# A change to a kernel

A Trainium2 kernel in raw Bass. Each change is traced through the code before it is run; then its result is given, and at the end why.

## The inputs

From the reference program:

~~~python
kernel_name = 'mk_flamingo_gated_d2_seqx_r4_7be636'
~~~

The reference program's inputs, by name, type and shape:

~~~text
x: float32 [16, 112, 256]
ctx_1024: float32 [16, 375, 256]
mask_BxS2_ik0: int32 [16, 375]
g_xattn: float32 [2]
g_ffn: float32 [2]
L0_xattn_ln_t_g: float32 [256]
L0_xattn_ln_t_b: float32 [256]
L0_xattn_ln_a_g: float32 [256]
L0_xattn_ln_a_b: float32 [256]
L0_xattn_Wq: float32 [256, 256]
L0_xattn_bq: float32 [256]
L0_xattn_Wk: float32 [256, 256]
L0_xattn_bk: float32 [256]
L0_xattn_Wv: float32 [256, 256]
L0_xattn_bv: float32 [256]
L0_xattn_ln_p_g: float32 [256]
L0_xattn_ln_p_b: float32 [256]
L0_ffn_router_DE: float32 [256, 8]
L0_ffn_w1_eDF: float32 [8, 256, 704]
L0_ffn_w3_eDF: float32 [8, 256, 704]
L0_ffn_w2_eFD: float32 [8, 704, 256]
L0_ffn_ws1_DF: float32 [256, 704]
L0_ffn_ws3_DF: float32 [256, 704]
L0_ffn_ws2_FD: float32 [704, 256]
L1_xattn_w1_w: float32 [256, 256]
L1_xattn_w1_b: float32 [256]
L1_xattn_w2_w: float32 [256, 512]
L1_xattn_w2_b: float32 [256]
L1_ffn_Wr: float32 [256, 8]
L1_ffn_rb: float32 [8]
L1_ffn_W1: float32 [8, 256, 512]
L1_ffn_W2: float32 [8, 512, 256]
L1_ffn_W3: float32 [8, 256, 512]
L1_ffn_Ws1: float32 [256, 512]
L1_ffn_Ws2: float32 [512, 256]
L1_ffn_Ws3: float32 [256, 512]
~~~

## The kernel

This version passes the check below. Parts that the changes do not touch are left out, as marked.

~~~python
from contextlib import ExitStack
import concourse.bass as bass
from concourse import mybir
F32 = mybir.dt.float32
I32 = mybir.dt.int32
ACT = mybir.ActivationFunctionType
ALU = mybir.AluOpType
AX_X = mybir.AxisListType.X
P = 128
NB, T, S, D = 16, 112, 375, 256
KD = D // P
SJ = 3
SR = S // SJ
SPLIT = 112
# ... lines 15 to 20 stand in the diff
EPS = 1e-5
BIG = 3.0e38
GT = 4
GN = GT * T
FIRST, LAST = -4, NB + 5
VECTORS, SMALL = 6, 11
class Layer:
    def __init__(self, n, F, K):
        self.n, self.F, self.K = n, F, K
        self.FC = -(-F // P)
        self.tiles = NB * T * K // P + E - 1
        self.halves = -(-F // 512)
        self.FH = F // self.halves
        self.early = NB // GT - n
        self.loop_hi = 4 + (self.tiles - 4) // 4 * 4
    def rows(self, c):
        return min(P, self.F - c * P)
LAYERS = (Layer(0, 704, 1), Layer(1, 512, 2))
class Arena:
    def __init__(self, *parts):
        self.parts = [[t, a, b] for t, a, b in parts]
    def take(self, *shape):
        n = 1
        for s in shape:
            n *= s
        for part in self.parts:
            t, a, b = part
            if a + n <= b:
                part[1] = a + n
                v = t[:, a:a + n]
                if len(shape) == 2:
                    v = v.rearrange("p (a b) -> p a b", a=shape[0])
                if len(shape) == 3:
                    v = v.rearrange("p (a b c) -> p a b c", a=shape[0], b=shape[1])
                if len(shape) == 4:
                    v = v.rearrange("p (a b c d) -> p a b c d", a=shape[0], b=shape[1], c=shape[2])
                return v
        raise ValueError("arena is full")
class Count:
    def __init__(self, sem, start=0):
        self.sem, self.start = sem, start
    def at(self, value):
        return value + self.start if self.start else value
class Steps:
    def __init__(self, count):
        self.sem, self.n, self.base = count.sem if count else None, 0, 0
# ... lines 67 to 79 left out
def tile_of(t, b):
    return t[0:T, bass.ds(b, 1), :].rearrange("p a d -> p (a d)")
def flamingo(nc, x, ctx, mask, g_xattn, g_ffn, ln_t_g, ln_t_b, ln_a_g, ln_a_b, Wq, bq, Wk, bk, Wv, bv, ln_p_g,
# ... lines 83 to 88 left out
    with stack:
# ... lines 90 to 96 left out
        xn_rows = [nc.dram_tensor(f"xn_rows{l.n}", [NB, T, D], F32, kind="Internal").ap() for l in LAYERS]
        WCOLS = LAYERS[0].F * 4 * E + LAYERS[0].FC * D * E
        W = sb("expert_weights", WCOLS)
        xs_t = sb("x_stream", NB * D)
        xnT_t = sb("xn_turned", KD * NB * T)
        R = sb("work", 7936)
        KT = sb("layer_constants", 1792)
        fixed = sb("fixed", 800)
        ints = sb("ints", 160, I32)
        ps = stack.enter_context(nc.psum_tensor("ps", [P, 8, 512], F32))
        xs = xs_t[:, :].rearrange("p (b d) -> p b d", b=NB)
        xnT = xnT_t[:, :].rearrange("p (k n) -> p k n", k=KD)
        def expert_views(l):
            n13 = E * 4 * l.F
            gu = W[:, 0:n13].rearrange("p (e m k f) -> p e m k f", e=E, m=2, k=KD)
            back = W[:, n13:n13 + E * l.FC * D].rearrange("p (e c d) -> p e c d", e=E, c=l.FC)
# ... lines 113 to 119 left out
        ones = f.take(P)
        before = f.take(T)
# ... lines 122 to 126 left out
        gates_raw, tanh_g = f.take(4), f.take(4)
# ... lines 128 to 143 left out
        def one_layer(kind, name, l):
            return Count(sem(f"{kind}{l.n}_{name}"))
# ... lines 146 to 149 left out
        A, B = [], []
        for l in LAYERS:
# ... lines 152 to 225 left out
            a.xnT_ready = both_layers("a_xnT_ready", l, NB)
# ... lines 227 to 229 left out
            a.raw_in = [one_layer("a", f"raw_in{u}", l) for u in range(4 if l.n == 0 else KV1)]
            a.rows_out0 = both_layers("a_rows_out0", l, 16 * NB // 2)
            a.rows_out1 = both_layers("a_rows_out1", l, 16 * NB // 2)
            A.append(a)
            m = Ffn()
            if l.n == 0:
# ... lines 236 to 248 stand in the diff
            m.tab = sar.take(NB * l.K, (2 - l.n) * l.tiles)
            m.oht = m.tab[:, :, 0:l.tiles] if l.n == 0 else sar.take(NB * l.K, l.tiles)
            early = m.ohc.rearrange("p n c -> p (n c)")
            (m.sel, m.eq, m.oh0, m.oh1, m.both, m.acc, m.acc2, m.tot, m.rank) = (
                early[:, j * NB * E:(j + 1) * NB * E].rearrange("p (b e) -> p b e", e=E) for j in range(9))
# ... lines 254 to 267 left out
            m.dest = sar.take(NB * l.K)
            m.rev_i, m.thr_i, m.tile_i, m.dest_i = (sar.take(n).bitcast(I32) for n in (E, 14, l.tiles, NB * l.K))
# ... lines 270 to 276 stand in the diff
                g4 = rar.take(4, D)
                m.g = [g4[:, u] for u in range(4)]
            m.gT = rar.take(2, KD, P)
            m.silu = rar.take(l.F)
            m.mid = rar.take(l.F)
            m.midT = rar.take(l.FC, P)
# ... lines 283 to 288 stand in the diff
            m.ranks_read = one_layer("f", "ranks_read", l)
            m.disp_pe = one_layer("f", "disp_pe", l)
            m.disp_ready = one_layer("f", "disp_ready", l)
            m.lk_ready = one_layer("f", "lk_ready", l)
            m.gate_ready = one_layer("f", "gate_ready", l)
            m.own_dve = one_layer("f", "own_dve", l)
            m.tab_ready = one_layer("f", "tab_ready", l)
            m.tab_done = one_layer("f", "tab_done", l)
            m.tab_read = one_layer("f", "tab_read", l)
            m.slots_ready = one_layer("f", "slots_ready", l)
            if l.n == 0:
                m.late_in = one_layer("f", "late_in", l)
                m.midT_d = one_layer("f", "midT_d", l)
# ... lines 302 to 343 left out
        def load_expert(eng, l, e4, s):
            g_w, u_w, b_w = expert_w[l.n]
            gu = W[:, 0:E * 4 * l.F].rearrange("p (q f) -> p q f", f=l.F)
            q = l.FC * D // 4
            back = W[:, E * 4 * l.F:E * (4 * l.F + l.FC * D)]
            for m_, w in ((0, g_w), (1, u_w)):
                src = w.rearrange("e d f -> (e d) f")[bass.ds(e4 * (D // 4), D), :].rearrange("(k p) f -> p k f", p=P)
                eng.dma_start(gu[:, bass.ds(e4 + 2 * m_, 2)], src).then_inc(s.sem, 16)
            full = l.F // P
            rows = b_w.rearrange("e f d -> (e f) d")
            eng.dma_start(back[:, bass.ds(e4 * q, full * D)].rearrange("p (c d) -> p c d", d=D),
                          rows[bass.ds(e4 * (l.F // 4), full * P), :].rearrange("(c p) d -> p c d", p=P)
                          ).then_inc(s.sem, 16)
            if full < l.FC:
                r = l.rows(full)
                eng.dma_start(back[0:r, bass.ds(e4 * q + full * D, D)], rows[bass.ds(e4 * (l.F // 4) + full * P, r), :]
                              ).then_inc(s.sem, 16)
        DMAS = [3 + (l.F % P > 0) for l in LAYERS]
        def attention_left(eng, l):
            a = A[l.n]
            eng.wait_ge(a.final_read.sem, a.final_read.at(NB))
            eng.wait_ge(a.logits_ready.sem, a.logits_ready.at(NB))
            eng.wait_ge(a.xnT_ready.sem, a.xnT_ready.at(NB))
            if l.n == 0:
                eng.wait_ge(a.x_done.sem, a.x_done.at(NB))
            eng.wait_ge(a.xb_ready.sem, a.xb_ready.at(NB))
            for s in (a.rows_out0, a.rows_out1):
                eng.wait_ge(s.sem, s.at(16 * NB // 2))
# ... lines 372 to 374 left out
        def run_tiles(eng, l, body, first):
            for i in range(first, l.tiles + 1):
                body(i, i % 4)
        def load_shared(eng, l):
            a, m = A[l.n], B[l.n]
            g_w, u_w, b_w = shared_w[l.n]
            if l.n == 0:
                eng.wait_ge(a.normed.sem, a.normed.at(NB))
            for k_, w in ((0, g_w), (1, u_w)):
                eng.dma_start(m.ws_gu[:, k_], w.rearrange("(k p) f -> p k f", p=P)).then_inc(m.shared_in.sem, 16)
            if l.n == 0:
# ... lines 386 to 394 stand in the diff
            a = a0 = A[0]
            def x_load(lo, hi):
                sp.dma_start(xs[0:T, lo:hi], x[lo:hi].rearrange("b t d -> t b d")).then_inc(x_in[hi.bit_length() - 2], 16)
            def ctx_load(l, b):
                if not has(b):
                    return
                a = A[l.n]
# ... lines 402 to 409 left out
                rows = ctx[b].rearrange("(p j) d -> p (j d)", j=SJ)
                flat = dst.rearrange("p j d -> p (j d)")
                sp.dma_start(flat[0:SPLIT], rows[0:SPLIT]).then_inc(landed.sem, 16)
                sp.dma_start(flat[SPLIT:SR], rows[SPLIT:SR]).then_inc(landed.sem, 16)
# ... lines 414 to 460 left out
            def experts(l):
# ... lines 462 to 466 left out
                sp.wait_ge(m.shared_done.sem, m.shared_done.at(l.early))
# ... lines 468 to 484 left out
            def back(j, u):
                if due(j - 3):
                    sp.wait_ge(m.fin_ready.sem, m.fin_ready.at(j - 3))
                src = yg[1][0:2 * NB * T, :].rearrange("(k n) d -> n k d", k=2)[bass.ds(j * T, T)]
                sp.dma_start(m.fin[0:T, u], src).then_inc(fin_in[u].sem, 16)
            def store(j, u):
                sp.wait_ge(m.fin_ready.sem, m.fin_ready.at(j + 1))
                sp.dma_start(out[bass.ds(j, 1)].rearrange("a t d -> t (a d)"), tile_of(xs, j)).then_inc(m.out_done.sem, 16)
# ... lines 493 to 502 left out
        def _(act):
# ... lines 504 to 506 left out
            def setup(l):
                a = A[l.n]
                if l.n == 0:
# ... lines 510 to 513 left out
                    nc.scalar.copy(a.WqT, ps[:, 0, :].rearrange("p (k d) -> p k d", k=KD)).then_inc(a.setup_act.sem, 1)
                    nc.scalar.copy(a.WkT, ps[:, 1, :].rearrange("p (k d) -> p k d", k=KD)).then_inc(a.setup_act.sem, 1)
# ... lines 516 to 526 left out
                    nc.scalar.copy(c0[0:T], ps[0:T, 3, 4:5]).then_inc(a.setup_act.sem, 1)
                    act.wait_ge(small_in, 16 * SMALL)
                    nc.scalar.activation(tanh_g, gates_raw, ACT.Tanh).then_inc(tanh_ready, 1)
                else:
                    act.wait_ge(a.setup_pe.sem, a.setup_pe.at(1))
                    nc.scalar.copy(a.w1T, ps[:, 0, :].rearrange("p (k d) -> p k d", k=KD)).then_inc(a.setup_act.sem, 1)
# ... lines 533 to 535 left out
            def attention(l):
                a = A[l.n]
                def body(i, u):
# ... lines 539 to 549 left out
                    if has(b):
# ... lines 551 to 553 left out
                        nc.scalar.copy(xnT[:, :, b * T:(b + 1) * T],
                                       ps[:, 2, KD * T:2 * KD * T].rearrange("p (k t) -> p k t", k=KD)
                                       ).then_inc(a.xnT_ready.sem, 1)
                    b, v = i + 2, (u + 2) % 4
                    if has(b):
                        if due(b - 1):
                            act.wait_ge(a.scores_done.sem, a.scores_done.at(b - 1))
                        nc.scalar.copy(a.kT[:, v % 2], ps[:, 0:KD, 0:S]).then_inc(a.kT_ready.sem, 1)
# ... lines 562 to 605 left out
                    if has(b):
                        act.wait_ge(a.router_done.sem, a.router_done.at(b + 1))
                        nc.scalar.activation(tile_of(logits, b), ps[0:T, 3, 264:264 + E], ACT.Copy,
                                             scale=1.0 if l.n == 0 else SCALE).then_inc(a.logits_ready.sem, 1)
                    b, v = i + 2, (u + 2) % 4
                    if has(b):
# ... lines 612 to 616 left out
                                                       scale=ga_c[:, k:k + 1] if l.n == 0 else 1.0)
                        if l.n == 0:
# ... lines 619 to 625 stand in the diff
                nc.scalar.activation(token_w[0:T].rearrange("p b k -> p k b")[:, 0:l.K], m.lw[0:T, 0:l.K], ACT.Sigmoid
                                     ).then_inc(m.gate_ready.sem, 1)
            def shared(l, late=False):
                a, m = A[l.n], B[l.n]
                def group(g):
                    for c in range(l.FC):
                        n = g * l.FC + c
                        r = l.rows(c)
# ... lines 634 to 653 stand in the diff
            def routed(l):
                m = B[l.n]
                C1 = 4
                def turn(i, u):
                    if has(i, l.tiles):
                        act.wait_ge(m.gturn_done.sem, m.gturn_done.at(i + 1))
                        nc.scalar.copy(m.gT[:, u % 2], ps[:, 4, 0:KD * P].rearrange("p (k t) -> p k t", k=KD)
# ... lines 661 to 686 left out
            act.wait_ge(B[0].rout_done.sem, B[0].rout_done.at(LAYERS[0].tiles))
# ... lines 688 to 694 left out
        def _(pe):
            mm = nc.tensor.matmul
# ... lines 697 to 754 left out
            def attention(l):
                a = A[l.n]
                def body(i, u):
                    b, v = i, u
                    if has(b):
# ... lines 760 to 762 left out
                        pe.wait_ge(a.kT_ready.sem, a.kT_ready.at(b + 1))
# ... lines 764 to 771 left out
                    if isinstance(i, int) and due(upto(i - 5, NB)):
                        pe.wait_ge(a.xnT_ready.sem, a.xnT_ready.at(upto(i - 5, NB)))
# ... lines 774 to 781 left out
                    if has(b):
# ... lines 783 to 791 left out
                        if due(b):
                            pe.wait_ge(a.kT_ready.sem, a.kT_ready.at(b))
# ... lines 794 to 825 left out
                    if has(b):
                        pe.wait_ge(a.xnT_ready.sem, a.xnT_ready.at(b + 1))
# ... lines 828 to 832 left out
                    if has(b):
# ... lines 834 to 844 left out
                        for h in range(KD):
                            for k in range(KD):
                                ins = mm(ps[:, 3, h * T:(h + 1) * T], w[:, k, h * P:(h + 1) * P], a.tT[:, k],
                                         start=(k == 0), stop=(k == KD - 1))
                        if l.n == 0:
                            for k in range(KD):
                                ins = mm(ps[0:T, 3, 256:257], a.tT[:, k], wqbk[:, k:k + 1], start=(k == 0),
# ... lines 852 to 854 left out
                    if has(b):
                        pe.wait_ge(a.probs_ready.sem, a.probs_ready.at(b + 1))
                        if due(b):
                            pe.wait_ge(a.pT_ready.sem, a.pT_ready.at(b))
                        for j in range(SJ):
# ... lines 860 to 872 stand in the diff
                n, cols = NB * l.K, (2 - l.n) * l.tiles
                for j in range(n):
                    ins = mm(ps[:, 2, 0:cols], m.ohc[0:T, j], m.tab[0:T, j], start=(j == 0), stop=(j == n - 1))
                ins.then_inc(m.tab_done.sem, 1)
            def shared(l, late=False):
                a, m = A[l.n], B[l.n]
                if late:
# ... lines 880 to 883 left out
                    pe.wait_ge(m.y_ready.sem, m.y_ready.at(l.tiles))
                else:
# ... lines 886 to 898 stand in the diff
                        ins = mm(ps[0:T, 4 + j, 0:D], m.midT_s[0:r, c, j * T:(j + 1) * T], m.ws_back[0:r, c],
                                 start=(c == 0), stop=(c == l.FC - 1))
                    if c == l.FC - 1:
                        ins.then_inc(m.shared_done.sem, 1)
                def group(g):
                    for c in range(l.FC):
                        n = g * l.FC + c
                        r = l.rows(c)
                        for half, up_bank, free, done in ((0, c % 2, m.silu_ready, m.gate_done),
                                                          (1, 2 + c % 2, m.mid_ready, m.up_done)):
                            if due(n - 1):
# ... lines 910 to 927 stand in the diff
                else:
                    group(NB // GT - 1)
            def routed(l):
                m = B[l.n]
                g_in = (m.g_in0, m.g_in1, m.g_in2, m.g_in3)
                pe.wait_ge(m.weights_in.sem, m.weights_in.at(16 * DMAS[l.n] * (E - 1 + l.n)))
                if l.n == 0:
                    pe.wait_ge(m.late_in.sem, m.late_in.at(16 * DMAS[0]))
                pe.wait_ge(m.shared_read.sem, m.shared_read.at(GT * l.early))
# ... lines 937 to 947 left out
                def body(i, u):
                    turn(i + 1, u + 1)
                    if has(i, l.tiles):
                        e = pe.value_load(tile_expert[0:1, bass.ds(i, 1)], min_val=0, max_val=E - 1)
                        pe.wait_ge(m.gT_ready.sem, m.gT_ready.at(i + 1))
                        for half, free, done in ((0, m.rsilu_ready, m.rgate_done), (1, m.rmid_ready, m.rup_done)):
                            for h in range(l.halves):
# ... lines 955 to 961 left out
                                ins.then_inc(done.sem, 1)
# ... lines 963 to 994 left out
        def _(dve):
# ... lines 996 to 1003 left out
            def weights_before(a):
# ... lines 1005 to 1007 left out
                v_.tensor_tensor(bq_c, bq_c, ps[:, 4, 0:2], ALU.add).then_inc(bias_own, 1)
                v_.tensor_tensor(bk_c, bk_c, ps[:, 4, 2:4], ALU.add).then_inc(bias_own, 1)
# ... lines 1010 to 1014 left out
            def weights_after(a):
# ... lines 1016 to 1018 left out
                v_.tensor_scalar(a.bp, a.bp, tanh_g[:, 0:1], None, ALU.mult).then_inc(a.setup_dve.sem, 1)
# ... lines 1020 to 1026 left out
            def attention(l):
# ... lines 1028 to 1031 left out
                def body(i, u):
# ... lines 1033 to 1039 left out
                    def newton(n):
# ... lines 1041 to 1048 left out
                        else:
                            v_.scalar_tensor_tensor(rstd[:, w1, :] if n == 5 else guess, newt, ROOT[n // 3][1], guess,
                                                    ALU.add, ALU.mult).then_inc(chain.sem, chain.one())
                    newton(0)
                    b, v = i, u
                    if has(b):
# ... lines 1055 to 1057 left out
                        else:
                            mask_in = (a.mask_in0, a.mask_in1)[v % 2]
                            dve.wait_ge(mask_in.sem, mask_in.at(16 * (b // 2 + 1) if isinstance(b, int)
# ... lines 1061 to 1064 left out
                            v_.tensor_tensor_reduce(a.probs[0:T], ps[0:T, 4, 0:S], a.mask_add[0:T, v % 2],
                                                    1.0, -BIG, ALU.add, ALU.max, smax[0:T]).then_inc(own.sem, own.one())
                    newton(1)
                    if has(b) and l.n == 0:
                        dve.wait_ge(own.sem, own.total())
                        v_.scalar_tensor_tensor(smax[0:T], smax[0:T], cq[0:T, v:v + 1], cq[0:T, v:v + 1],
                                                ALU.add, ALU.subtract).then_inc(own.sem, own.one())
# ... lines 1072 to 1077 left out
                    if has(b) and l.n == 1:
                        y_in = a.y_in[b % YR]
                        dve.wait_ge(y_in.sem, y_in.at(16 * (b // YR + 1)))
                        v_.scalar_tensor_tensor(tile_of(xs, b), a.y[0:T, b % YR], tanh_g[0:T, 2:3],
                                                tile_of(xs, b), ALU.mult, ALU.add).then_inc(a.x2_done.sem, 1)
# ... lines 1083 to 1089 left out
                    if has(b):
# ... lines 1091 to 1095 left out
                        v_.bn_stats(bn[0:T, 5], tile_of(xs, b)).then_inc(own.sem, own.one())
# ... lines 1097 to 1118 left out
                    if has(b) and l.n == 0:
# ... lines 1120 to 1123 left out
                        v_.scalar_tensor_tensor(tile_of(xs, b), a.cross[0:T, w1], rstd[0:T, w1, 3:4], tile_of(xs, b),
                                                ALU.mult, ALU.add).then_inc(a.x_done.sem, 1)
# ... lines 1126 to 1140 left out
                    if has(i - 3):
# ... lines 1142 to 1144 left out
                        v_.bn_stats(bn[0:T, 4], tile_of(xs, i - 3)).then_inc(own.sem, own.one())
# ... lines 1146 to 1153 left out
                    if l.n == 0:
                        v_.tensor_scalar(uvar[:, 0:5], mv[:, w, 0:5, 1], EPS, None, ALU.add
                                         ).then_inc(own.sem, own.one())
                        v_.tensor_scalar(uvar[:, 5:6], mv[:, w, 5:6, 1], 1.0 + EPS, EPS * EPS, ALU.mult,
                                         ALU.add).then_inc(own.sem, own.one())
                    else:
                        v_.tensor_scalar(uvar, mv[:, w, :, 1], EPS, None, ALU.add).then_inc(own.sem, own.one())
                    dve.wait_ge(own.sem, own.total())
                    v_.tensor_scalar(guess.bitcast(I32), uvar.bitcast(I32), -0.5, float(0x5f1ffff9), ALU.mult,
                                     ALU.add).then_inc(chain.sem, chain.one())
                def final(b, v):
                    dve.wait_ge(a.final_done.sem, a.final_done.at(b + 1))
                    dve.wait_ge(own.sem, own.total())
                    if l.n == 0:
                        if due(b - 1):
                            dve.wait_ge(a.x_done.sem, a.x_done.at(b - 1))
                        v_.scalar_tensor_tensor(a.cross[0:T, v % 2], ps[0:T, 7, 0:D], rinv[0:T, v:v + 1],
                                                a.vbias[0:T], ALU.mult, ALU.add).then_inc(a.final_read.sem, 1)
                    else:
# ... lines 1173 to 1176 left out
                        v_.scalar_tensor_tensor(tile_of(xs, b), ps[0:T, 7, 0:D], rinv[0:T, v:v + 1],
                                                tile_of(xs, b), ALU.mult, ALU.add).then_inc(a.final_read.sem, 1)
                def tail(i, u):
                    b = i + 2
                    if l.n == 1 and has(b):
                        dve.wait_ge(a.xpart_done.sem, a.xpart_done.at(b + 1))
                        dve.wait_ge(a.xb_ready.sem, a.xb_ready.at(b + 1))
# ... lines 1184 to 1189 stand in the diff
                dve.wait_ge(m.iota_done.sem, m.iota_done.at(6))
                attention_left(dve, l)
# ... lines 1192 to 1198 left out
                (v_.tensor_tensor(m.sel[0:T], logits[0:T], over_b(rb_bc[0:T]), ALU.add) if l.n else
                v_.tensor_copy(m.sel[0:T], logits[0:T])).then_inc(own.sem, own.one())
                dve.wait_ge(own.sem, own.total())
                for k in range(l.K):
                    oh = (m.oh0, m.oh1)[k]
                    v_.tensor_reduce(m.mx[0:T], m.sel[0:T], AX_X, ALU.max).then_inc(own.sem, own.one())
# ... lines 1205 to 1219 left out
                    v_.tensor_reduce(m.lk[0:T, k], m.acc[0:T], AX_X, ALU.add).then_inc(own.sem, own.one())
# ... lines 1221 to 1224 left out
                else:
                    v_.tensor_tensor(m.both[0:T], m.oh0[0:T], m.oh1[0:T], ALU.add).then_inc(m.disp_sel.sem, 1)
# ... lines 1227 to 1230 left out
                v_.tensor_copy(m.dest[0:T], m.dest_i[0:T]).then_inc(own.sem, own.one())
                v_.tensor_copy(m.padf, m.pad_i).then_inc(own.sem, own.one())
# ... lines 1233 to 1241 stand in the diff
                dve.wait_ge(own.sem, own.total())
                src, dst = m.acc, m.acc2
                d = 1
                while d < NB:
                    v_.tensor_copy(dst[0:T, 0:d], src[0:T, 0:d]).then_inc(own.sem, own.one())
                    v_.tensor_tensor(dst[0:T, d:NB], src[0:T, d:NB], src[0:T, 0:NB - d], ALU.add
                                       ).then_inc(own.sem, own.one())
# ... lines 1249 to 1254 stand in the diff
                dve.wait_ge(own.sem, own.total())
                v_.tensor_reduce(m.ntile[0:T], m.cmp[0:T], AX_X, ALU.add).then_inc(own.sem, own.one())
# ... lines 1257 to 1261 left out
                while d < E:
                    v_.tensor_copy(c2[0:T, 0:d], c1[0:T, 0:d]).then_inc(own.sem, own.one())
                    v_.tensor_tensor(c2[0:T, d:E], c1[0:T, d:E], c1[0:T, 0:E - d], ALU.add).then_inc(own.sem, own.one())
# ... lines 1265 to 1271 left out
                v_.tensor_tensor(dst[0:T], src[0:T], tot, ALU.subtract).then_inc(own.sem, own.one())
                dve.wait_ge(own.sem, own.total())
                v_.tensor_tensor(src[0:T], dst[0:T], m.rank[0:T], ALU.add).then_inc(own.sem, own.one())
                dve.wait_ge(own.sem, own.total())
                v_.tensor_tensor(dst[0:T], src[0:T], over_b(c2[0:T]), ALU.add).then_inc(own.sem, own.one())
# ... lines 1277 to 1288 left out
                v_.tensor_reduce(m.texp[0:T], m.tcmp[0:T], AX_X, ALU.add).then_inc(own.sem, own.one())
# ... lines 1290 to 1297 left out
                v_.tensor_scalar(m.padz[0:T], m.tile_no[0:T], 1.0, float(P), ALU.add, ALU.mult).then_inc(own.sem, own.one())
# ... lines 1299 to 1302 left out
                v_.tensor_reduce(m.tlf[0:T], m.oht[0:T], AX_X, ALU.add).then_inc(own.sem, own.one())
# ... lines 1304 to 1321 left out
            def slots(l):
# ... lines 1323 to 1332 left out
                else:
                    v_.tensor_scalar(m.slotf, found, -1.0, 0.0, ALU.add, ALU.max).then_inc(own.sem, own.one())
                dve.wait_ge(own.sem, own.total())
                if l.n == 1:
# ... lines 1337 to 1339 left out
                    v_.tensor_tensor(slot_token[:, 0:l.tiles], m.slotf, m.second, ALU.add).then_inc(own.sem, own.one())
                v_.scalar_tensor_tensor(slot_dest[:, 0:l.tiles], found, -1.0, m.padz, ALU.add, ALU.add
                                        ).then_inc(m.tab_read.sem, 1)
                dve.wait_ge(own.sem, own.total())
                dve.wait_ge(m.tab_read.sem, m.tab_read.at(1))
# ... lines 1345 to 1351 stand in the diff
                        r = l.rows(c)
                        dve.wait_ge(m.silu_ready.sem, m.silu_ready.at(n + 1))
# ... lines 1354 to 1376 stand in the diff
                    if has(i, l.tiles):
                        u = u % 4
                        dve.wait_ge(m.rout_done.sem, m.rout_done.at(i + 1))
                        if not isinstance(i, int) or i >= 2:
                            yscat = (m.yscat0, m.yscat1, m.yscat2, m.yscat3)[(u - 2) % 4]
                            j = i - 2
                            dve.wait_ge(yscat.sem, yscat.at(16 * (j // 4 + 1)
                                                          if isinstance(j, int) else 4 * (j - (u - 2) % 4) + 16))
# ... lines 1385 to 1420 left out
            v_.tensor_scalar(token_w[0:T], token_w[0:T], tanh_g[0:T, 3:4], None, ALU.mult).then_inc(own.sem, own.one())
            dve.wait_ge(own.sem, own.total())
            fin_in = (m.fin_in0, m.fin_in1, m.fin_in2, m.fin_in3)
            def add(j, u):
                dve.wait_ge(fin_in[u].sem, fin_in[u].at(16 * (j // 4 + 1) if isinstance(j, int) else 4 * (j - u) + 16))
                xt = tile_of(xs, j)
# ... lines 1427 to 1439 left out
            dve.wait_ge(m.shared_read.sem, m.shared_read.at(NB))
# ... lines 1441 to 1443 left out
        def _(pool):
            g_ = nc.gpsimd
            g_.memset(ident, 0.0).then_inc(ident_ready, 1)
            g_.memset(ones, 1.0).then_inc(ident_ready, 1)
# ... lines 1448 to 1465 left out
            def attention(l):
                a = A[l.n]
                def body(i, u):
                    b = i + 3
                    if has(b):
                        offset = a.bp if l.n == 0 else a.b2
                        if l.n == 0 and isinstance(b, int) and b == 0:
                            pool.wait_ge(a.setup_dve.sem, a.setup_dve.at(2))
# ... lines 1474 to 1488 stand in the diff
                g_.iota(m.rev_i, pattern=[[-1, E]], base=E, channel_multiplier=0).then_inc(m.iota_done.sem, 1)
                g_.iota(m.thr_i, pattern=[[P, 14]], base=0, channel_multiplier=0).then_inc(m.iota_done.sem, 1)
                g_.iota(m.tile_i, pattern=[[1, l.tiles]], base=0, channel_multiplier=0).then_inc(m.iota_done.sem, 1)
                g_.iota(m.dest_i, pattern=[[T, NB], [NB * T, l.K]], base=1, channel_multiplier=1
                        ).then_inc(m.iota_done.sem, 1)
# ... lines 1494 to 1501 stand in the diff
                yscat = (m.yscat0, m.yscat1, m.yscat2, m.yscat3)
                g_in = (m.g_in0, m.g_in1, m.g_in2, m.g_in3)
                rows = xn_rows[l.n].rearrange("b t d -> (b t) d")
                def gather(i):
# ... lines 1506 to 1510 left out
                    g_.indirect_dma_start(out=m.g[i % 4], out_offset=None, in_=rows,
# ... lines 1512 to 1515 left out
                for i in range(l.tiles):
# ... lines 1517 to 1519 left out
                    g_.indirect_dma_start(out=yg[l.n][:, :],
                                          out_offset=bass.IndirectOffsetOnAxis(ap=slot_dest[:, i:i + 1], axis=0),
                                          in_=m.yo[:, i % 2], in_offset=None).then_inc(yscat[i % 4].sem, 16)
            for l in LAYERS:
                if l.n == 1:
                    a = A[1]
                    pool.wait_ge(B[0].shared_done.sem, B[0].shared_done.at(NB // GT))
# ... lines 1527 to 1529 left out
                    g_.tensor_scalar(a.b2, a.b2, tanh_g[:, 1:2], None, ALU.mult).then_inc(a.setup_dve.sem, 1)
                    pool.wait_ge(a.setup_dve.sem, a.setup_dve.at(1))
# ... lines 1532 to 1538 stand in the diff
        'L0_ffn_w3_eDF', 'L0_ffn_w2_eFD', 'L0_ffn_ws1_DF', 'L0_ffn_ws3_DF', 'L0_ffn_ws2_FD', 'L1_xattn_w1_w',
        'L1_xattn_w1_b', 'L1_xattn_w2_w', 'L1_xattn_w2_b', 'L1_ffn_Wr', 'L1_ffn_rb', 'L1_ffn_W1', 'L1_ffn_W2',
# ... lines 1541 to 1560 left out
~~~

## The check

Each version is built for the chip and then run in the instruction-level simulator with its race detector on. The run must end, and the outputs must be finite and agree with the reference within bounds. A version can fail by a data race, a semaphore race, a deadlock, NaN or inf, wrong values, a read of memory that it has not written, or a refusal by the build. The simulator fills memory that was never written with NaN and refuses most reads of bytes that still belong to an earlier tile.

## Change 1, to the kernel above

~~~diff
--- before.py
+++ after.py
@@ -15,6 +15,7 @@
 KV1 = 8
 YR = 4
 LOADS = ({3: 0, 6: 1, 9: 2, 12: 3}, {0: 0, 2: 1, 5: 2, 7: 3, 9: 4, 11: 5, 13: 6, 15: 7})
+DRAIN = NB - 1
 ROOT = ((0.703952253, 0.703952253 * 2.38924456), (0.5 * (1.0 + 3.2e-7), 1.5 * (1.0 + 3.2e-7)))
 E = 8
 SCALE = D ** -0.5
@@ -236,13 +237,14 @@
                 m.midT_s = Arena((R, 0, 2688)).take(l.FC, GN)
                 m.ws_gu = Arena((R, 3072, 5888)).take(2, KD, l.F)
                 m.ws_back = Arena((R, 6400, 7936)).take(l.FC, D)
-                m.silu_s = Arena((KT, 0, 1024)).take(2, GN)
+                m.silu_s = [KT[:, 0:GN], R[:, 5888:5888 + GN]]
             else:
                 far = Arena((W, used1 + 4096, WCOLS))
                 m.ws_gu = far.take(2, KD, l.F)
                 m.ws_back = far.take(l.FC, D)
                 m.midT_s = far.take(l.FC, GN)
-                m.silu_s = far.take(2, GN)
+                silu2 = far.take(2, GN)
+                m.silu_s = [silu2[:, 0], silu2[:, 1]]
                 m.fin = R[:, 1024:3072].rearrange("p (a b c) -> p a b c", a=4, b=2)
             sar = Arena(*spare[0]) if l.n == 0 else Arena((R, 0, 7936), (W, used1, used1 + 4096))
             m.ohc = sar.take(NB * l.K, P)
@@ -270,7 +272,7 @@
             m.col_i = m.tcmp.rearrange("p a b -> p (a b)")[:, 0:P].bitcast(I32)
             if l.n == 0:
                 rar = Arena((R, 0, 2688), (R, 3072, 5888))
-                m.g = [R[:, 2688:2944], R[:, 5888:6144], R[:, 6144:6400], KT[:, 1024:1280]]
+                m.g = [R[:, 2688:2944], KT[:, 448:704], KT[:, 704:960], KT[:, 1024:1280]]
                 m.gslot = R[:, 2944:2944 + l.tiles]
             else:
                 rar = Arena((R, 0, 7936))
@@ -283,6 +285,7 @@
             m.yo = rar.take(2, D)
             m.weights_in = one_layer("f", "weights_in", l)
             m.shared_in = one_layer("f", "shared_in", l)
+            m.back_in = one_layer("f", "back_in", l)
             m.iota_done = one_layer("f", "iota_done", l)
             m.up_copied = one_layer("f", "up_copied", l)
             m.disp_sel = one_layer("f", "disp_sel", l)
@@ -386,9 +389,9 @@
                 eng.wait_ge(a.scores_done.sem, a.scores_done.at(NB))
             full = l.F // P
             eng.dma_start(m.ws_back[:, 0:full], b_w[0:full * P].rearrange("(c p) d -> p c d", p=P)
-                          ).then_inc(m.shared_in.sem, 16)
+                          ).then_inc(m.back_in.sem, 16)
             if full < l.FC:
-                eng.dma_start(m.ws_back[0:l.rows(full), full], b_w[full * P:l.F]).then_inc(m.shared_in.sem, 16)
+                eng.dma_start(m.ws_back[0:l.rows(full), full], b_w[full * P:l.F]).then_inc(m.back_in.sem, 16)
         block = stack.enter_context(nc.Block())
         @block.sync
         def _(sp):
@@ -619,7 +622,20 @@
                             ins = nc.scalar.activation(cq[0:T, v:v + 1], ps[0:T, 3, 256:257], ACT.Identity,
                                                        bias=c0[0:T])
                         ins.then_inc(a.q_ready.sem, 1)
+                    if 0 <= i - DRAIN < l.FC:
+                        first_chunk(l, i - DRAIN)
                 loop(body)
+            def first_chunk(l, c):
+                m = B[l.n]
+                r = l.rows(c)
+                act.wait_ge(m.gate_done.sem, m.gate_done.at(c + 1))
+                if c > 1:
+                    act.wait_ge(m.mid_ready.sem, m.mid_ready.at(c - 1))
+                nc.scalar.activation(m.silu_s[c % 2][0:r], ps[0:r, 0, 0:GN], ACT.Silu).then_inc(m.silu_ready.sem, 1)
+                act.wait_ge(m.up_done.sem, m.up_done.at(c + 1))
+                nc.scalar.copy(m.midT_s[0:r, c], ps[0:r, 1, 0:GN]).then_inc(m.up_copied.sem, 1)
+                if l.n == 0 and c in (1, 3, 5):
+                    load_expert(act, l, 4 * (4 + c // 2), m.weights_in)
             def gates(l):
                 m = B[l.n]
                 act.wait_ge(m.lk_ready.sem, m.lk_ready.at(1))
@@ -634,20 +650,17 @@
                         act.wait_ge(m.gate_done.sem, m.gate_done.at(n + 1))
                         if due(n - 1):
                             act.wait_ge(m.mid_ready.sem, m.mid_ready.at(n - 1))
-                        nc.scalar.activation(m.silu_s[0:r, c % 2], ps[0:r, c % 2, 0:GN], ACT.Silu
+                        nc.scalar.activation(m.silu_s[c % 2][0:r], ps[0:r, c % 2, 0:GN], ACT.Silu
                                              ).then_inc(m.silu_ready.sem, 1)
-                        if g < 2 or late:
+                        if g == 1 or late:
                             act.wait_ge(m.up_done.sem, m.up_done.at(n + 1))
                             nc.scalar.copy(m.midT_s[0:r, c], ps[0:r, 2 + c % 2, 0:GN]).then_inc(m.up_copied.sem, 1)
-                        if l.n == 0 and g == 0 and c in (1, 3, 5):
-                            load_expert(act, l, 4 * (4 + c // 2), m.weights_in)
                 if late:
                     act.wait_ge(m.shared_done.sem, m.shared_done.at(l.early))
                     group(NB // GT - 1)
                     return
                 act.wait_ge(a.cross_done.sem, a.cross_done.at(NB))
                 act.wait_ge(a.final_done.sem, a.final_done.at(NB))
-                group(0)
                 gates(l)
                 for g in range(1, l.early):
                     group(g)
@@ -860,13 +873,30 @@
                             ins = nc.tensor.transpose(ps[0:SR, 5, j * T:(j + 1) * T],
                                                       a.probs[0:T, j * SR:(j + 1) * SR], ident[0:T, 0:T])
                         ins.then_inc(a.pT_done.sem, 1)
+                    if 0 <= i - DRAIN < l.FC:
+                        first_chunk(l, i - DRAIN)
                 loop(body)
+            def first_chunk(l, c):
+                a, m = A[l.n], B[l.n]
+                r = l.rows(c)
+                if c == 0:
+                    pe.wait_ge(m.shared_in.sem, m.shared_in.at(32))
+                    pe.wait_ge(a.kT_ready.sem, a.kT_ready.at(NB))
+                    pe.wait_ge(a.xnT_ready.sem, a.xnT_ready.at(GT))
+                else:
+                    pe.wait_ge(m.silu_ready.sem, m.silu_ready.at(c))
+                    pe.wait_ge(m.up_copied.sem, m.up_copied.at(c))
+                for half, done in ((0, m.gate_done), (1, m.up_done)):
+                    for k in range(KD):
+                        ins = mm(ps[0:r, half, 0:GN], m.ws_gu[:, half, k, c * P:c * P + r], xnT[:, k, 0:GN],
+                                 start=(k == 0), stop=(k == KD - 1))
+                    ins.then_inc(done.sem, 1)
             def ranks(l):
                 m = B[l.n]
                 pe.wait_ge(m.disp_sel.sem, m.disp_sel.at(1))
                 sel = m.both[0:T].rearrange("p b e -> p (b e)")
-                mm(ps[0:T, 4, 0:NB * E], before[0:T], sel, start=True, stop=True)
-                mm(ps[0:T, 5, 0:NB * E], ones[0:T, 0:T], sel, start=True, stop=True).then_inc(m.disp_pe.sem, 1)
+                mm(ps[0:T, 2, 0:NB * E], before[0:T], sel, start=True, stop=True)
+                mm(ps[0:T, 3, 0:NB * E], ones[0:T, 0:T], sel, start=True, stop=True).then_inc(m.disp_pe.sem, 1)
             def table(l):
                 m = B[l.n]
                 pe.wait_ge(m.tab_ready.sem, m.tab_ready.at(1))
@@ -886,13 +916,11 @@
                     pe.wait_ge(a.logits_ready.sem, a.logits_ready.at(NB))
                     pe.wait_ge(a.crossT_ready.sem, a.crossT_ready.at(NB))
                     pe.wait_ge(a.final_read.sem, a.final_read.at(NB))
-                    pe.wait_ge(m.shared_in.sem, m.shared_in.at(16 * DMAS[l.n]))
+                    pe.wait_ge(m.back_in.sem, m.back_in.at(16 * (DMAS[l.n] - 2)))
                     pe.wait_ge(a.xnT_ready.sem, a.xnT_ready.at(NB))
                 def back(g, c):
                     pe.wait_ge(m.mid_ready.sem, m.mid_ready.at(g * l.FC + c + 1))
-                    if c == 0 and isinstance(g, int) and g == 0:
-                        pe.wait_ge(m.ranks_read.sem, m.ranks_read.at(2))
-                    elif c == 0:
+                    if c == 0 and g:
                         pe.wait_ge(m.shared_read.sem, m.shared_read.at(g * GT))
                     r = l.rows(c)
                     for j in range(GT):
@@ -910,18 +938,25 @@
                                 pe.wait_ge(free.sem, free.at(n - 1))
                             if g == 2 and c == 0 and half == 1:
                                 pe.wait_ge(m.tab_read.sem, m.tab_read.at(1))
+                            if g == 1 and c == 0:
+                                pe.wait_ge(m.silu_ready.sem, m.silu_ready.at(n))
+                                pe.wait_ge(m.up_copied.sem, m.up_copied.at(n))
+                                if half:
+                                    pe.wait_ge(m.ranks_read.sem, m.ranks_read.at(2))
                             pe.nop(nofuse=True)
                             for k in range(KD):
                                 ins = mm(ps[0:r, up_bank, 0:GN], m.ws_gu[:, half, k, c * P:c * P + r],
                                          xnT[:, k, bass.ds(g * GN, GN)], start=(k == 0), stop=(k == KD - 1))
                             ins.then_inc(done.sem, 1)
-                        if isinstance(g, int) and g == 0 and c == 1:
-                            ranks(l)
                         if c:
                             back(g, c - 1)
                     back(g, l.FC - 1)
                 if not late:
-                    for g in range(l.early):
+                    for c in range(l.FC):
+                        back(0, c)
+                        if c == 2:
+                            ranks(l)
+                    for g in range(1, l.early):
                         group(g)
                         if g == 1:
                             table(l)
@@ -1184,6 +1219,14 @@
                         v_.scalar_tensor_tensor(tile_of(xs, b), ps[0:T, 7, D:2 * D], tanh_a, tile_of(xs, b), ALU.mult,
                                                 ALU.add).then_inc(a.xpart_read.sem, 1)
                 loop(body)
+            def results(l, g):
+                m = B[l.n]
+                tanh_f = tanh_g[0:T, 2 + l.n:3 + l.n]
+                dve.wait_ge(m.shared_done.sem, m.shared_done.at(g + 1))
+                for j in range(GT):
+                    xt = tile_of(xs, g * GT + j)
+                    v_.scalar_tensor_tensor(xt, ps[0:T, 4 + j, 0:D], tanh_f, xt, ALU.mult, ALU.add
+                                            ).then_inc(m.shared_read.sem, 1)
             def dispatch(l):
                 a, m = A[l.n], B[l.n]
                 own = Steps(m.own_dve)
@@ -1233,9 +1276,9 @@
                 v_.tensor_copy(m.colf[0:T], m.col_i[0:T]).then_inc(own.sem, own.one())
                 dve.wait_ge(m.disp_pe.sem, m.disp_pe.at(1))
                 tot = m.tot[0:T]
-                v_.tensor_copy(tot, ps[0:T, 5, 0:NB * E].rearrange("p (b e) -> p b e", b=NB)
+                v_.tensor_copy(tot, ps[0:T, 3, 0:NB * E].rearrange("p (b e) -> p b e", b=NB)
                                ).then_inc(m.ranks_read.sem, 1)
-                v_.tensor_copy(m.rank[0:T], ps[0:T, 4, 0:NB * E].rearrange("p (b e) -> p b e", b=NB)
+                v_.tensor_copy(m.rank[0:T], ps[0:T, 2, 0:NB * E].rearrange("p (b e) -> p b e", b=NB)
                                ).then_inc(m.ranks_read.sem, 1)
                 dve.wait_ge(m.ranks_read.sem, m.ranks_read.at(2))
                 v_.tensor_copy(m.acc[0:T], tot).then_inc(own.sem, own.one())
@@ -1249,6 +1292,7 @@
                     dve.wait_ge(own.sem, own.total())
                     src, dst = dst, src
                     d *= 2
+                results(l, 0)
                 count = src[0:T, NB - 1].unsqueeze(2).to_broadcast([T, E, 14])
                 v_.tensor_tensor(m.cmp[0:T], count, m.thr[0:T].unsqueeze(1).to_broadcast([T, E, 14]),
                                  ALU.is_gt).then_inc(own.sem, own.one())
@@ -1345,7 +1389,6 @@
                 dve.nop(nofuse=True).then_inc(m.slots_ready.sem, 1)
             def shared(l, late=False):
                 m = B[l.n]
-                tanh_f = tanh_g[0:T, 2 + l.n:3 + l.n]
                 def middles(g):
                     for c in range(l.FC):
                         n = g * l.FC + c
@@ -1354,23 +1397,16 @@
                         dve.wait_ge(m.up_done.sem, m.up_done.at(n + 1))
                         if c == 0:
                             dve.wait_ge(m.shared_done.sem, m.shared_done.at(g))
-                        v_.tensor_tensor(m.midT_s[0:r, c], m.silu_s[0:r, c % 2], ps[0:r, 2 + c % 2, 0:GN], ALU.mult
+                        v_.tensor_tensor(m.midT_s[0:r, c], m.silu_s[c % 2][0:r], ps[0:r, 2 + c % 2, 0:GN], ALU.mult
                                          ).then_inc(m.mid_ready.sem, 1)
-                def results(g):
-                    dve.wait_ge(m.shared_done.sem, m.shared_done.at(g + 1))
-                    for j in range(GT):
-                        xt = tile_of(xs, g * GT + j)
-                        v_.scalar_tensor_tensor(xt, ps[0:T, 4 + j, 0:D], tanh_f, xt, ALU.mult, ALU.add
-                                                ).then_inc(m.shared_read.sem, 1)
                 if late:
-                    results(NB // GT - 1)
+                    results(l, NB // GT - 1)
                     return
-                results(0)
                 slots(l)
-                results(1)
+                results(l, 1)
                 for g in range(2, l.early):
                     middles(g)
-                    results(g)
+                    results(l, g)
             def routed(l):
                 m = B[l.n]
                 def out(i, u):
@@ -1474,15 +1510,16 @@
                         pool.wait_ge(a.xt_ready.sem, a.xt_ready.at(b + 1))
                         g_.tensor_tensor(tile_of(xs, b), tile_of(xs, b), offset[0:T], ALU.add
                                          ).then_inc(a.xb_ready.sem, 1)
+                    if 0 <= i - DRAIN < l.FC:
+                        middle(l, 0, i - DRAIN, 0)
                 loop(body)
-            def shared_middles(l, g, copied):
+            def middle(l, g, c, copied):
                 m = B[l.n]
-                for c in range(l.FC):
-                    r = l.rows(c)
-                    pool.wait_ge(m.silu_ready.sem, m.silu_ready.at(g * l.FC + c + 1))
-                    pool.wait_ge(m.up_copied.sem, m.up_copied.at(copied + c + 1))
-                    g_.tensor_tensor(m.midT_s[0:r, c], m.silu_s[0:r, c % 2], m.midT_s[0:r, c], ALU.mult
-                                     ).then_inc(m.mid_ready.sem, 1)
+                r = l.rows(c)
+                pool.wait_ge(m.silu_ready.sem, m.silu_ready.at(g * l.FC + c + 1))
+                pool.wait_ge(m.up_copied.sem, m.up_copied.at(copied + c + 1))
+                g_.tensor_tensor(m.midT_s[0:r, c], m.silu_s[c % 2][0:r], m.midT_s[0:r, c], ALU.mult
+                                 ).then_inc(m.mid_ready.sem, 1)
             def dispatch(l):
                 a, m = A[l.n], B[l.n]
                 attention_left(pool, l)
@@ -1494,8 +1531,8 @@
                 g_.iota(m.pad_i, pattern=[[P, l.tiles]], base=NB * T * l.K + 1, channel_multiplier=1
                         ).then_inc(m.iota_done.sem, 1)
                 g_.iota(m.col_i, pattern=[[1, P]], base=0, channel_multiplier=0).then_inc(m.iota_done.sem, 1)
-                for g in range(2):
-                    shared_middles(l, g, g * l.FC)
+                for c in range(l.FC):
+                    middle(l, 1, c, l.FC)
                 pool.wait_ge(m.slots_ready.sem, m.slots_ready.at(1))
             def routed(l):
                 m = B[l.n]
@@ -1532,7 +1569,8 @@
                 attention(l)
                 dispatch(l)
                 routed(l)
-            shared_middles(LAYERS[1], NB // GT - 1, 2 * LAYERS[1].FC)
+            for c in range(LAYERS[1].FC):
+                middle(LAYERS[1], NB // GT - 1, c, 2 * LAYERS[1].FC)
 _INS = ['x', 'ctx_1024', 'mask_BxS2_ik0', 'g_xattn', 'g_ffn', 'L0_xattn_ln_t_g', 'L0_xattn_ln_t_b',
         'L0_xattn_ln_a_g', 'L0_xattn_ln_a_b', 'L0_xattn_Wq', 'L0_xattn_bq', 'L0_xattn_Wk', 'L0_xattn_bk',
         'L0_xattn_Wv', 'L0_xattn_bv', 'L0_xattn_ln_p_g', 'L0_xattn_ln_p_b', 'L0_ffn_router_DE', 'L0_ffn_w1_eDF',
~~~

### Trace

1. Hunks in order.
 - `DRAIN = NB - 1` = 15.
 - `silu_s` becomes two views. Layer 0 uses `KT[:, 0:448]` and `R[:, 5888:6336]`; layer 1 keeps its far W space.
 - `m.g` for layer 0 moves slots 1 and 2 to `KT[448:704]` and `KT[704:960]`.
 - `back_in` is added, and `load_shared` counts the `ws_back` DMAs on it.
 - ACT gets `first_chunk`, run in the attention loop at i = 15 onward, and issues experts 4, 5, 6 there. Its `group(0)` goes away.
 - PE gets `first_chunk` on banks 0 and 1. `ranks` moves to banks 2 and 3, after `back(0, 2)`. New waits stand at `g == 1 and c == 0`.
 - DVE reads ranks from banks 3 and 2, and `results(l, 0)` moves into `dispatch`.
 - Pool runs `middle` for group 0 inside attention, group 1 in dispatch, and layer 1's late group at the end.

2. Does every chunk run? `0 <= i - DRAIN < l.FC` needs i = 15..20 for layer 0 (FC = 6) and 15..18 for layer 1 (FC = 4). With `FIRST, LAST = -4, NB + 5` = -4, 21, an exclusive range ends at 20. The body of `loop` is left out, but PE's `upto(i - 5, NB)` fits a last trip with i - 5 = 15. Could i be a register? `a.y_in[b % YR]` indexes a Python list and `xnT[:, :, b * T:(b + 1) * T]` is a plain slice, so i is an int.

3. Is the matmul input ready? PE at c = 0 waits `shared_in.at(32)`: exactly two gate/up DMAs count there, 16 each, so 32 is the full total. `xnT_ready.at(4)` covers columns 0:448. `back_in.at(16 * (DMAS[l.n] - 2))` is 32 for layer 0 (704 % 128 = 64, two DMAs) and 16 for layer 1 (one DMA). Both are full totals.

4. Can the load come too late and hang PE at i = 15? In layer 0 `load_shared` waits `normed.at(NB)` before the gate/up DMAs, and `scores_done.at(NB)` only before the back DMAs. PE needs only the former pair. Scores for b = 15 sit at b = i in PE's body 15, ahead of `first_chunk`. The call site is left out. If it followed something from trips after 15, a cycle would form; the explicit `normed` and `scores_done` waits suggest an earlier placement, but this stays unproved.

5. Banks 0 and 1. Their attention reader is `nc.scalar.copy(a.kT[:, v % 2], ps[:, 0:KD, 0:S])`, last at b = 15, i = 13. PE waits `kT_ready.at(NB)` = 16. For c = 1, PE waits `silu_ready.at(1)` and `up_copied.at(1)`, so both banks have been read. c = 5 waits for 5 and 5. While ACT reads bank 0, PE writes bank 1, a different bank. No collision on the printed lines.

6. silu and midT_s. ACT at c = 2 rewrites `silu_s[0]` after `mid_ready.at(1)`, which is pool's read of chunk 0; c = 5 waits `mid_ready.at(4)`, chunk 3. Pool waits `silu_ready.at(c + 1)` and `up_copied.at(c + 1)` and then multiplies in place. GpSimd touches only SBUF here, so the operands are legal.

7. A wait cycle among PE, ACT and pool? At i = 15 ACT waits `gate_done.at(1)` at its body's end, and PE produces it at its own body's end. Pool's attention work is b = i + 3, last at i = 12, so pool blocking in `middle` withholds nothing from attention. PE's printed body waits name earlier or same-trip ACT work. Order: PE(15), ACT(15), pool(15), then trip 16. No cycle shows.

8. Early overwrites of attention memory. `midT_s` is R[0:2688], chunk c at 448c, written at i = 15 + c. ACT writes after `up_done`, and the Trainium skill's tensor engine page says matmuls complete in program order, so every PE read issued earlier has finished. For layer 0, `silu_s[1]` at 5888 follows gate_done, hence `shared_in` and `normed.at(NB)`. The attention arenas are left out, so owners of R[0:2688], R[6144:6336], KT[0:448] and the W columns of experts 4 to 6 cannot be checked. The removed guard is that ACT used to wait `cross_done` and `final_done` at NB before these writes. The split of silu across KT and R looks like avoidance of constants still live, but proves nothing.

9. Layer 0 `g`. Old silu took KT[0:896]; the new one stops at 448, so KT[448:960] does not meet it. g slots no longer lie in R[5888:6400], where `silu_s[1]` is still used in groups 2 and 3 as gathers begin. KT[1024:1280] is unchanged and disjoint. Any later layer 1 load into KT[448:960] is in omitted lines. Expert loads at c = 1, 3, 5 give e4 = 16, 20, 24, the same three as before, so `weights_in` still totals the same.

10. After attention PE waits logits, crossT, final_read, back_in and xnT at NB. `back(0, c)` writes banks 4 to 7: crossT_ready and final_read cover the late readers of cross and final; scores and pT were consumed before the final product. The old `ranks_read` wait for c = 0 is gone because ranks left banks 4 and 5. `ranks` in banks 2 and 3 follows xnT_ready(16), ACT's last read of bank 2, and logits_ready(16), ACT's last read of bank 3.

11. Group 1, layer 0, n = 6. Gate to bank 0 waits silu_ready(6) and up_copied(6), which free banks 0 and 1. Up to bank 2 waits `ranks_read.at(2)`, both DVE reads; c = 1 to bank 3 comes after that too. At c = 2, n = 8, bank 2 waits mid_ready(7), chunk 6's product. ACT's copy into `midT_s[0]` waits up_done(7), whose matmul follows all `back(0, *)` reads in matmul order. Layer 1, n = 4, gives the same with 4s.

12. Pool counts. `middle(l, 1, c, l.FC)` waits up_copied(FC + c + 1): FC from the first chunks plus `g == 1` copies. The late group uses 2 * FC = 8 for layer 1, matching. Groups 2 and up, apart from layer 1's late group, are multiplied by DVE without copies, as before.

13. Does `results(l, 0)` in dispatch block anything? It needs shared_done(1), from `back(0, FC - 1)`. PE first passes `ranks`, needing disp_sel, which DVE has already given; DVE then waits disp_pe before reaching results. ACT's `gates` needs lk_ready, also earlier in dispatch. Group 1's `back` waits shared_read(4), supplied by results(0). `table` then waits tab_ready, issued later by DVE without needing group 1. Iotas precede group 1's middles on pool, so iota_done(6) is met. Chain closed. `own` is untouched by results, and its xs tiles follow `attention_left(dve, l)`.

14. Weighing. All printed counts, banks and waits close. Riskiest new access: ACT's writes to `midT_s` and `silu_s`, with the early expert DMAs, during attention's drain. The closing line for PE readers is `act.wait_ge(m.up_done.sem, m.up_done.at(c + 1))` for `midT_s` and the expert DMAs, and `act.wait_ge(m.gate_done.sem, m.gate_done.at(c + 1))` for `silu_s`; other owners are unprinted. Second is the unprinted call site of `load_shared`, which could deadlock. The forecast is a pass, with a data race as the main alternative.

Verdict before the run: it passes the check (chance of passing: 70 in 100).

### Result

The version passed the check. It also gave the right result on a Trainium2 chip.

## Why change 1 passed

A near version failed with a semaphore race:

~~~text
SemaphoreRace: PE (I-2735) waits for semaphore $142 f0_shared_in >= 32, which can be met by SP (I-137) (incremented it to 16), SP (I-138) (incremented it to 32) and also by SP (I-140) (incremented it to 48), SP (I-141) (incremented it to 64): on hardware the wait may pass after either.
~~~

From that version to this one:

~~~diff
--- before.py
+++ after.py
@@ -286,4 +286,5 @@
             m.weights_in = one_layer("f", "weights_in", l)
             m.shared_in = one_layer("f", "shared_in", l)
+            m.back_in = one_layer("f", "back_in", l)
             m.iota_done = one_layer("f", "iota_done", l)
             m.up_copied = one_layer("f", "up_copied", l)
@@ -389,7 +390,7 @@
             full = l.F // P
             eng.dma_start(m.ws_back[:, 0:full], b_w[0:full * P].rearrange("(c p) d -> p c d", p=P)
-                          ).then_inc(m.shared_in.sem, 16)
+                          ).then_inc(m.back_in.sem, 16)
             if full < l.FC:
-                eng.dma_start(m.ws_back[0:l.rows(full), full], b_w[full * P:l.F]).then_inc(m.shared_in.sem, 16)
+                eng.dma_start(m.ws_back[0:l.rows(full), full], b_w[full * P:l.F]).then_inc(m.back_in.sem, 16)
         block = stack.enter_context(nc.Block())
         @block.sync
@@ -916,5 +917,5 @@
                     pe.wait_ge(a.crossT_ready.sem, a.crossT_ready.at(NB))
                     pe.wait_ge(a.final_read.sem, a.final_read.at(NB))
-                    pe.wait_ge(m.shared_in.sem, m.shared_in.at(16 * DMAS[l.n]))
+                    pe.wait_ge(m.back_in.sem, m.back_in.at(16 * (DMAS[l.n] - 2)))
                     pe.wait_ge(a.xnT_ready.sem, a.xnT_ready.at(NB))
                 def back(g, c):
~~~

The place most open to a fault is the new early wait on the shared weights. `first_chunk` on PE needs only the two gate/up loads and waits `m.shared_in.at(32)`, while `load_shared` later issues the `ws_back` loads. With `.then_inc(m.back_in.sem, 16)` on those, exactly two DMAs of 16 raise `shared_in`, so 32 is its full total and only one set of increments meets it. The back loads are waited for separately with `m.back_in.at(16 * (DMAS[l.n] - 2))`: 32 in layer 0, 16 in layer 1.

The near version kept all four layer 0 loads on `f0_shared_in`. Its message names the PE wait for 32 and the SP increments to 16 and 32 (I-137, I-138), then 48 and 64 (I-140, I-141). The differing lines show that the last two are the `ws_back` loads. The rule comes from the message, and the Trainium skill's DMA page gives the ground: a DMA's engines finish independently, so increments of a later DMA on the same semaphore can fill the count before the earlier one has landed. PE could then have read `ws_gu` before it was complete. The old wait for `16 * DMAS[l.n]`, 64 in layer 0, was the full total and safe; the early partial wait is what made sharing the semaphore a race here.

The trace in hindsight. The forecast was right. Step 3 decided it: it found that only two DMAs count on `shared_in`, that 32 is the full total, and that `back_in` totals 32 and 16. It did not spell out that sharing one semaphore would let the back loads fill the count.

Step 2 inferred the loop's range and Step 4 left the call site of `load_shared` open; the pass shows no deadlock there. Step 8 rested on left-out arena lines; the simulator run met no race over that memory. Steps 9 and 10 also leaned partly on omitted lines, namely later loads into KT and the late attention readers.

To carry over. When a wait is moved forward to need only the first DMAs of a semaphore, check that no later DMA, ordered neither after that wait nor after the increments it counts, increments the same semaphore; the partial count must be the full total of the increments that are not so ordered.
